# Pre-layernorm graph attention layer with residual, masked softmax over adjacency

A Trainium2 kernel in raw Bass, and a series of changes to it. Each change is traced through the code, then its result is given.

The first phase walks 64 tiles of 128 rows in eight groups: the Vector engine computes layernorm statistics, ACT applies scale, shift and Relu, and PE transposes each tile and multiplies it by `wx`, which also yields the two attention scores. The Vector engine adds `h` to `x` in `xg[s]`, and Pool stores that sum to `out`. The second phase runs eight blocks of 1024 rows over 64 column tiles: ACT and the Vector engine build masked softmax weights in `ring`, split into `p_hi` and `p_lo`, and PE accumulates them against `node_hi` and `node_lo` in eight PSUM banks. Each block is copied to `acc`, divided by its row sums and added to `out` by an accumulating DMA. All ordering between engines is by hand-counted semaphores, and `ring`, `w_buf`, `r_buf` and `acc` are reused between the phases.

## The reference

~~~python
import numpy as np
import jax
import jax.numpy as jnp
def _softmax(x, axis=-1):
    return jax.nn.softmax(x, axis=axis)
def _gelu(x):
    return jax.nn.gelu(x, approximate=True)
def _silu(x):
    return jax.nn.silu(x)
def _sigmoid(x):
    return jax.nn.sigmoid(x)
def _layernorm(x, axis=-1, eps=1e-5):
    m = jnp.mean(x, axis=axis, keepdims=True)
    v = jnp.var(x, axis=axis, keepdims=True)
    return (x - m) / jnp.sqrt(v + eps)
def _scatter_add(tgt, idx, src, axis=0):
    return tgt.at[idx].add(src)
def _segment_sum(src, seg, n):
    return jax.ops.segment_sum(src, seg, n)
kernel_name = 'mk_adj_preln_d1_adj_256_60d84c'
def setup_inputs(seed: int = 0):
    np.random.seed(seed)
    _w = jnp.asarray
    def _rec_inputs():
        import jax
        import jax.numpy as jnp
        _gk = jax.random.key(seed)
        x = -0.0005207 + 1.001 * jax.random.normal(jax.random.fold_in(_gk, 1), (8192, 256), jnp.float32)
        _a = jax.random.bernoulli(jax.random.fold_in(_gk, 2), 0.00390625, (8192, 8192))
        adj = _a.astype(jnp.int32)
        return x, adj
    x, adj = _rec_inputs()
    def _L0_gnn_setup():
        import jax, jax.numpy as jnp
        import numpy as np
        NEG_INF = -9000000000000000.0
        key = jax.random.key(seed)
        k1, k2, k3, k4 = jax.random.split(key, 4)
        N, F = (8192, 256)
        node = jax.random.normal(k1, (N, F), dtype=jnp.float32)
        adj = jax.random.randint(k2, (N, N), 0, 2, dtype=jnp.int32)
        W = jax.random.normal(k3, (F, F), dtype=jnp.float32) * (1.0 / np.sqrt(F))
        a = jax.random.normal(k4, (2 * F, 1), dtype=jnp.float32) * (1.0 / np.sqrt(F))
        return {'node': node, 'adj': adj, 'W': W, 'a': a}
    _L0_gnn_all = _L0_gnn_setup()
    _L0_gnn_in = {k: v for k, v in _L0_gnn_all.items() if k in ('W', 'a', )}
    del _L0_gnn_all
    return {
        "x": x,
        "adj": adj,
        "L0_gnn_W": _L0_gnn_in["W"],
        "L0_gnn_a": _L0_gnn_in["a"],
    }
def reference(x, adj, L0_gnn_W, L0_gnn_a):
    import jax
    import jax.numpy as jnp
    def _L0_gnn_ref(node, adj, W, a):
        import jax, jax.numpy as jnp
        import numpy as np
        NEG_INF = -9000000000000000.0
        h = node @ W
        Fdim = W.shape[0]
        s1 = h @ a[:Fdim, 0]
        s2 = h @ a[Fdim:, 0]
        e = jax.nn.leaky_relu(s1[:, None] + s2[None, :], negative_slope=0.01)
        e = jnp.where(adj > 0, e, jnp.float32(NEG_INF))
        att = jax.nn.softmax(e, axis=1)
        return h + att @ node
    h = jnp.maximum(_layernorm(x, axis=-1), 0.0)
    x = x + _L0_gnn_ref(h, adj, L0_gnn_W, L0_gnn_a)
    return x
_drawn_inputs = setup_inputs
def setup_inputs(seed=0):
    import zlib
    import numpy as np
    out = dict(_drawn_inputs(seed))
    spreads = {}
    factors = {}
    for name, (base, spread) in spreads.items():
        noise = np.random.default_rng([zlib.crc32(name.encode()), seed]).standard_normal(out[name].shape)
        drawn = base * np.exp(spread * noise) if base else spread * noise
        out[name] = jnp.asarray(drawn.astype(out[name].dtype))
    for name, factor in factors.items():
        out[name] = (out[name] * factor).astype(out[name].dtype)
    return out
~~~

## The kernel

This version passes the check below.

~~~python
from contextlib import ExitStack
import concourse.bass as bass
from concourse import mybir
P = 128
EPS = 1e-5
SLOPE = 0.01
TINY = 1e-30
ALU = mybir.AluOpType
ACT = mybir.ActivationFunctionType
AX_X = mybir.AxisListType.X
F32 = mybir.dt.float32
F32R = mybir.dt.float32r
I32 = mybir.dt.int32
def gat_layer(nc: bass.Bass, x: bass.AP, adj_t: bass.AP, w: bass.AP, a: bass.AP, out: bass.AP):
    N, F = x.shape
    T = N // P
    NB, _, _, IB = adj_t.shape
    TB = IB // P
    FD = F + 2
    KF = F // P
    G = 8
    XS = 4
    NI = T // G // XS
    U = 8
    Q = T // U
    HS = 4
    LS = 2
    assert TB == 8 and G * F == 2 * IB and Q >= 3
    x_t = x.rearrange("(t p) f -> p t f", p=P)
    out_t = out.rearrange("(t p) f -> p t f", p=P)
    adj_flat = adj_t.rearrange("b t p i -> p (b t) i")
    r_dram = nc.dram_tensor("r_rows", [T, P], F32, kind="Internal").ap()
    with ExitStack() as ctx:
        def sb(name, shape, dt):
            return ctx.enter_context(nc.sbuf_tensor(name, shape, dt))
        def sem(name):
            return ctx.enter_context(nc.semaphore(name))
        node_hi = sb("node_hi", [P, T, FD], F32R)
        node_lo = sb("node_lo", [P, T, F], F32R)
        ring = sb("ring", [P, U, IB], I32)
        w_buf = sb("w_buf", [P, LS, IB], F32)
        p_hi = sb("p_hi", [P, HS, IB], F32R)
        p_lo = sb("p_lo", [P, LS, IB], F32R)
        r_buf = sb("r_buf", [P, 2 * F + KF * FD], F32)
        acc = sb("acc", [P, TB, FD], F32)
        f1 = sb("f1", [P, T], F32)
        f2 = sb("f2", [P, T], F32)
        neg_f1 = sb("neg_f1", [P, T], F32)
        s_cols = sb("s_cols", [P, T, 2], F32)
        tmp = sb("tmp", [P, 2, T], F32)
        ident = sb("ident", [P, P], F32)
        s2_max = sb("s2_max", [P, 2], F32)
        stats = sb("stats", [P, G, 6], F32)
        nrm = sb("nrm", [P, 9, G], F32)
        denom = sb("denom", [P, 2, TB], F32)
        psum = ctx.enter_context(nc.psum_tensor("psum", [P, 8, 512], F32))
        ring_f = ring[:, :, :].bitcast(F32)
        ones = node_hi[:, :, F:FD]
        r_row = r_buf[:, 0:IB]
        xg = [ring_f[:, 2 * s:2 * s + 2, :].rearrange("p a (k f) -> p (a k) f", f=F) for s in range(XS)]
        node = [w_buf[:, :, :].rearrange("p a (k f) -> p (a k) f", f=F), acc[:, :, 0:F]]
        node_t = [r_buf[:, s * F:(s + 1) * F] for s in range(2)]
        wx = r_buf[:, 2 * F:2 * F + KF * FD].rearrange("p (k n) -> p k n", k=KF)
        a_row = acc[:, 0:2, 0:F]
        products = w_buf[:, 0, :].rearrange("p (n f) -> p n f", f=F)
        r_turned = acc[0:T, 0, 0:P]
        mean_diff, mean_sum, squares, var_eps, std, rs0, newton, rstd, shift = (nrm[:, n, :] for n in range(9))
        s1, s2 = s_cols[:, :, 0], s_cols[:, :, 1]
        x_loaded = [sem(f"x_loaded{s}") for s in range(XS)]
        xh_stored = [sem(f"xh_stored{s}") for s in range(XS)]
        weights_loaded = sem("weights_loaded")
        ident_ready = sem("ident_ready")
        ones_ready = sem("ones_ready")
        wx_ready = sem("wx_ready")
        stats_done = sem("stats_done")
        moments_done = sem("moments_done")
        var_ready = sem("var_ready")
        std_ready = sem("std_ready")
        newton_done = sem("newton_done")
        norm_ready = sem("norm_ready")
        node_ready = sem("node_ready")
        hi_ready = sem("hi_ready")
        lo_ready = sem("lo_ready")
        turned = sem("turned")
        node_t_ready = sem("node_t_ready")
        h_ready = sem("h_ready")
        h_used = sem("h_used")
        s2_max_ready = sem("s2_max_ready")
        c_ready = sem("c_ready")
        arguments_ready = sem("arguments_ready")
        exps_ready = sem("exps_ready")
        factors_ready = sem("factors_ready")
        r_ready = sem("r_ready")
        r_stored = sem("r_stored")
        row_loaded = sem("row_loaded")
        adj_loaded = [sem(f"adj_loaded{u}") for u in range(U // 2)]
        w_ready = sem("w_ready")
        t_ready = sem("t_ready")
        p_hi_ready = sem("p_hi_ready")
        p_lo_ready = sem("p_lo_ready")
        step_done = sem("step_done")
        acc_ready = sem("acc_ready")
        acc_free = sem("acc_free")
        denom_done = sem("denom_done")
        scaled = sem("scaled")
        out_added = sem("out_added")
        block = ctx.enter_context(nc.Block())
        @block.sync
        def _(sp):
            sp.dma_start(wx[:, :, 0:F], w.rearrange("(k p) n -> p k n", p=P)).then_inc(weights_loaded, 16)
            sp.dma_start(a_row, a.rearrange("(s n) o -> (s n o)", s=2).partition_broadcast(P)
                         .rearrange("p (s n) -> p s n", s=2)).then_inc(weights_loaded, 16)
            with sp.Fori(0, NI) as i:
                for s in range(XS):
                    sp.wait_ge(xh_stored[s], 16 * i)
                    sp.dma_start(xg[s], x_t[:, bass.ts(i * XS + s, G), :]).then_inc(x_loaded[s], 16)
            for u in range(U // 2):
                sp.wait_ge(xh_stored[u], 16 * NI)
                sp.dma_start(ring[:, 2 * u:2 * u + 2, :], adj_flat[:, 2 * u:2 * u + 2, :]).then_inc(adj_loaded[u], 16)
                if u == 0:
                    sp.wait_ge(acc_free, TB)
                    sp.dma_start(r_dram, r_turned).then_inc(r_stored, 16)
            with sp.Fori(1, NB * Q) as n:
                for u in range(U // 2):
                    sp.wait_ge(p_lo_ready, n * U + (2 * u + 2 - U))
                    sp.dma_start(ring[:, 2 * u:2 * u + 2, :],
                                 adj_flat[:, bass.ts(n * (U // 2) + u, 2), :]).then_inc(adj_loaded[u], 16)
        @block.gpsimd
        def _(pool):
            nc.gpsimd.memset(ident[:, :], 0.0).then_inc(ident_ready, 1)
            pool.wait_ge(ident_ready, 1)
            nc.gpsimd.affine_select(out=ident[:, :], in_=ident[:, :], compare_op=ALU.not_equal, fill=1.0, base=0,
                                    pattern=[[-1, P]], channel_multiplier=1).then_inc(ident_ready, 1)
            nc.gpsimd.memset(ones.bitcast(F32), 1.0).then_inc(ones_ready, 1)
            with pool.Fori(0, NI) as i:
                for s in range(XS):
                    pool.wait_ge(h_used, (i * XS + s + 1) * G)
                    pool.dma_start(out_t[:, bass.ts(i * XS + s, G), :], xg[s]).then_inc(xh_stored[s], 16)
            pool.wait_ge(s2_max_ready, 1)
            nc.gpsimd.partition_all_reduce(s2_max[:, 1:2], s2_max[:, 0:1], P, bass.bass_isa.ReduceOp.max)\
                .then_inc(c_ready, 1)
            def load_row(b):
                pool.dma_start(r_row, r_dram.rearrange("t p -> (t p)")[bass.ts(b, IB)].partition_broadcast(P))\
                    .then_inc(row_loaded, 16)
            def add_out(b):
                pool.wait_ge(scaled, b + 1)
                pool.dma_start(out_t[:, bass.ts(b, TB), :], acc[:, :, 0:F], accum_op=ALU.add).then_inc(out_added, 16)
            pool.wait_ge(r_stored, 16)
            for s in range(XS):
                pool.wait_ge(xh_stored[s], 16 * NI)
            load_row(0)
            with pool.Fori(0, NB - 1) as b:
                pool.wait_ge(w_ready, (b + 1) * T)
                load_row(b + 1)
                add_out(b)
            add_out(NB - 1)
            pool.wait_ge(out_added, 16 * NB)
        @block.scalar
        def _(act):
            act.wait_ge(wx_ready, KF * 2)
            with act.Fori(0, NI) as i:
                for s in range(XS):
                    g = i * XS + s
                    act.wait_ge(var_ready, g + 1)
                    nc.scalar.activation(std, var_eps, ACT.Sqrt).then_inc(std_ready, 1)
                    act.wait_ge(norm_ready, g + 1)
                    for k in range(G):
                        nc.scalar.activation(node[s % 2][:, k, :], xg[s][:, k, :], ACT.Relu, bias=shift[:, k:k + 1],
                                             scale=rstd[:, k:k + 1]).then_inc(node_ready, 1)
                    act.wait_ge(node_ready, (g + 1) * G)
                    nc.scalar.activation(node_hi[:, bass.ts(g, G), 0:F], node[s % 2], ACT.Copy).then_inc(hi_ready, 1)
                    for k in range(G):
                        act.wait_ge(turned, g * G + k + 1)
                        act.wait_ge(h_ready, g * G + k - 1 if s or k else g * G)
                        nc.scalar.activation(node_t[k % 2], psum[:, k % 2, 0:F], ACT.Copy).then_inc(node_t_ready, 1)
            act.wait_ge(arguments_ready, 2)
            nc.scalar.activation(f1[:, :], tmp[:, 0, :], ACT.Exp).then_inc(exps_ready, 1)
            nc.scalar.activation(f2[:, :], tmp[:, 0, :], ACT.Exp, scale=SLOPE).then_inc(exps_ready, 1)
            nc.scalar.activation(s_cols[:, :, 0], tmp[:, 1, :], ACT.Exp, scale=SLOPE - 1.0).then_inc(exps_ready, 1)
            act.wait_ge(factors_ready, 3)
            def weights(step, jt, k, free=True):
                if free:
                    act.wait_ge(t_ready, step - 1)
                nc.scalar.activation(w_buf[:, k % LS, :], r_row, ACT.Relu, bias=neg_f1[:, bass.ts(jt, 1)],
                                     scale=f2[:, bass.ts(jt, 1)]).then_inc(w_ready, 1)
            def high(step, k, free=True):
                act.wait_ge(t_ready, step + 1)
                if free:
                    act.wait_ge(step_done, step - (HS - 1))
                nc.scalar.activation(p_hi[:, k % HS, :], ring_f[:, k, :], ACT.Relu).then_inc(p_hi_ready, 1)
            def take_out(b):
                for it in range(TB):
                    if it < TB - 1:
                        act.wait_ge(acc_ready, b * (TB - 1) + it + 1)
                    else:
                        act.wait_ge(step_done, (b + 1) * T)
                    if it == 0:
                        act.wait_ge(out_added, 16 * b)
                    nc.scalar.activation(acc[:, it, :], psum[:, it, 0:FD], ACT.Copy).then_inc(acc_free, 1)
            def block_of_rows(b, first):
                act.wait_ge(row_loaded, 16 * (b + 1))
                weights(b * T, 0, 0, not first)
                for k in range(U):
                    weights(b * T + k + 1, k + 1, k + 1, not first or k >= 1)
                    high(b * T + k, k, not first or k >= HS)
                    if k == 1 and not first:
                        take_out(b - 1)
                with act.Fori(1, Q - 1) as q:
                    for k in range(U):
                        weights(b * T + q * U + k + 1, q * U + k + 1, k + 1)
                        high(b * T + q * U + k, k)
                for k in range(U):
                    if k < U - 1:
                        weights(b * T + (T - U) + k + 1, T - U + k + 1, k + 1)
                    high(b * T + (T - U) + k, k)
            block_of_rows(0, True)
            with act.Fori(1, NB) as b:
                block_of_rows(b, False)
            take_out(NB - 1)
        @block.vector
        def _(dve):
            dve.wait_ge(weights_loaded, 32)
            for k in range(KF):
                for s in range(2):
                    nc.vector.tensor_tensor_reduce(out=products[:, 2 * k + s, :], in0=wx[:, k, 0:F], in1=a_row[:, s, :], scale=1.0,
                                                   scalar=0.0, op0=ALU.mult, op1=ALU.add,
                                                   accum_out=wx[:, k, F + s:F + s + 1]).then_inc(wx_ready, 1)
            with dve.Fori(0, NI) as i:
                for s in range(XS):
                    g = i * XS + s
                    dve.wait_ge(x_loaded[s], 16 * (i + 1))
                    for k in range(G):
                        last = nc.vector.bn_stats(stats[:, k, :], xg[s][:, k, :])
                    last.then_inc(stats_done, 1)
                    dve.wait_ge(stats_done, g + 1)
                    nc.vector.tensor_tensor(mean_diff, stats[:, :, 1], stats[:, :, 4], ALU.subtract)
                    nc.vector.tensor_tensor(mean_sum, stats[:, :, 1], stats[:, :, 4], ALU.add)
                    nc.vector.tensor_tensor(squares, stats[:, :, 2], stats[:, :, 5], ALU.add).then_inc(moments_done, 1)
                    dve.wait_ge(moments_done, g * 2 + 1)
                    nc.vector.tensor_scalar(squares, squares, 1.0 / F, EPS, ALU.mult, ALU.add)
                    nc.vector.scalar_tensor_tensor(out=mean_diff, in0=mean_diff, scalar=0.25, in1=mean_diff,
                                                   op0=ALU.mult, op1=ALU.mult).then_inc(moments_done, 1)
                    dve.wait_ge(moments_done, g * 2 + 2)
                    nc.vector.tensor_tensor(var_eps, squares, mean_diff, ALU.add).then_inc(var_ready, 1)
                    dve.wait_ge(std_ready, g + 1)
                    nc.vector.reciprocal(rs0, std).then_inc(newton_done, 1)
                    dve.wait_ge(newton_done, g * 5 + 1)
                    nc.vector.tensor_tensor(newton, rs0, rs0, ALU.mult).then_inc(newton_done, 1)
                    dve.wait_ge(newton_done, g * 5 + 2)
                    nc.vector.tensor_tensor(newton, newton, var_eps, ALU.mult).then_inc(newton_done, 1)
                    dve.wait_ge(newton_done, g * 5 + 3)
                    nc.vector.tensor_scalar(newton, newton, -0.5, 1.5, ALU.mult, ALU.add).then_inc(newton_done, 1)
                    dve.wait_ge(newton_done, g * 5 + 4)
                    nc.vector.tensor_tensor(rstd, rs0, newton, ALU.mult).then_inc(newton_done, 1)
                    dve.wait_ge(newton_done, g * 5 + 5)
                    nc.vector.scalar_tensor_tensor(out=shift, in0=mean_sum, scalar=-0.5, in1=rstd, op0=ALU.mult,
                                                   op1=ALU.mult).then_inc(norm_ready, 1)
                    dve.wait_ge(hi_ready, g + 1)
                    nc.vector.tensor_tensor(node_lo[:, bass.ts(g, G), :], node[s % 2],
                                            node_hi[:, bass.ts(g, G), 0:F].bitcast(F32), ALU.subtract)\
                        .then_inc(lo_ready, 1)
                    for k in range(G):
                        dve.wait_ge(h_ready, g * G + k + 1)
                        nc.vector.tensor_copy(s_cols[:, bass.ts(g * G + k, 1), :].rearrange("p o s -> p (o s)"),
                                              psum[:, 4 + k % 4, F:FD])
                        nc.vector.tensor_tensor(xg[s][:, k, :], psum[:, 4 + k % 4, 0:F], xg[s][:, k, :], ALU.add)\
                            .then_inc(h_used, 1)
            dve.wait_ge(h_used, T)
            nc.vector.tensor_reduce(s2_max[:, 0:1], s2, AX_X, ALU.max).then_inc(s2_max_ready, 1)
            dve.wait_ge(c_ready, 1)
            nc.vector.tensor_scalar(tmp[:, 0, :], s2, s2_max[:, 1:2], None, ALU.subtract).then_inc(arguments_ready, 1)
            nc.vector.tensor_scalar(tmp[:, 1, :], s1, s2_max[:, 1:2], 0.0, ALU.add, ALU.max)\
                .then_inc(arguments_ready, 1)
            dve.wait_ge(exps_ready, 3)
            nc.vector.tensor_scalar(neg_f1[:, :], f1[:, :], -0.5, None, ALU.mult).then_inc(factors_ready, 1)
            nc.vector.tensor_scalar(f2[:, :], f2[:, :], 0.5, None, ALU.mult).then_inc(factors_ready, 1)
            nc.vector.tensor_scalar(f1[:, :], f1[:, :], 0.5, None, ALU.mult).then_inc(factors_ready, 1)
            dve.wait_ge(r_ready, 1)
            nc.vector.tensor_copy(r_turned, psum[0:T, 0, 0:P]).then_inc(acc_free, TB)
            dve.wait_ge(factors_ready, 3)
            def masked(step, jt, k, loaded):
                dve.wait_ge(w_ready, step + 1)
                if k % 2 == 0:
                    dve.wait_ge(adj_loaded[k // 2], loaded)
                nc.vector.scalar_tensor_tensor(out=ring_f[:, k, :], in0=w_buf[:, k % LS, :],
                                               scalar=f1[:, bass.ts(jt, 1)], in1=ring[:, k, :], op0=ALU.add,
                                               op1=ALU.min).then_inc(t_ready, 1)
            def low(step, k, free=True):
                dve.wait_ge(p_hi_ready, step + 1)
                if free:
                    dve.wait_ge(step_done, step - (LS - 1))
                nc.vector.scalar_tensor_tensor(out=p_lo[:, k % LS, :], in0=ring_f[:, k, :], scalar=0.0,
                                               in1=p_hi[:, k % HS, :].bitcast(F32), op0=ALU.max, op1=ALU.subtract)\
                    .then_inc(p_lo_ready, 1)
            def normalise(b):
                dve.wait_ge(acc_free, (b + 2) * TB)
                nc.vector.tensor_scalar(denom[:, 0, :], acc[:, :, F], TINY, None, ALU.max).then_inc(denom_done, 1)
                dve.wait_ge(denom_done, 2 * b + 1)
                nc.vector.reciprocal(denom[:, 1, :], denom[:, 0, :]).then_inc(denom_done, 1)
                dve.wait_ge(denom_done, 2 * b + 2)
                for it in range(TB):
                    last = nc.vector.tensor_scalar(acc[:, it, 0:F], acc[:, it, 0:F], denom[:, 1, it:it + 1], None,
                                                   ALU.mult)
                last.then_inc(scaled, 1)
            def block_of_rows(b, first):
                masked(b * T, 0, 0, 16 * (b * Q + 1))
                for k in range(U):
                    turn = b * Q + (2 if k == U - 1 else 1)
                    masked(b * T + k + 1, k + 1, (k + 1) % U, 16 * turn)
                    low(b * T + k, k, not first or k >= LS)
                    if k == 3 and not first:
                        normalise(b - 1)
                with dve.Fori(1, Q - 1) as q:
                    for k in range(U):
                        turn = b * Q + q + (2 if k == U - 1 else 1)
                        masked(b * T + q * U + k + 1, q * U + k + 1, (k + 1) % U, 16 * turn)
                        low(b * T + q * U + k, k)
                for k in range(U):
                    if k < U - 1:
                        masked(b * T + (T - U) + k + 1, T - U + k + 1, k + 1, 16 * (b * Q + Q))
                    low(b * T + (T - U) + k, k)
            block_of_rows(0, True)
            with dve.Fori(1, NB) as b:
                block_of_rows(b, False)
            normalise(NB - 1)
        @block.tensor
        def _(pe):
            pe.wait_ge(ident_ready, 2)
            pe.wait_ge(wx_ready, KF * 2)
            def turn_tile(g, s, k):
                pe.wait_ge(node_ready, g * G + k + 1)
                for kf in range(KF):
                    last = nc.tensor.transpose(psum[:, k % 2, kf * P:(kf + 1) * P],
                                               node[s % 2][:, k, kf * P:(kf + 1) * P], ident[:, :])
                last.then_inc(turned, 1)
            with pe.Fori(0, NI) as i:
                for s in range(XS):
                    g = i * XS + s
                    turn_tile(g, s, 0)
                    for k in range(G):
                        if k < G - 1:
                            turn_tile(g, s, k + 1)
                        pe.wait_ge(node_t_ready, g * G + k + 1)
                        pe.wait_ge(h_used, g * G + k - 3 if s or k >= 3 else g * G)
                        for kf in range(KF):
                            last = nc.tensor.matmul(psum[:, 4 + k % 4, 0:FD], node_t[k % 2][:, kf * P:(kf + 1) * P],
                                                    wx[:, kf, :], start=(kf == 0), stop=(kf == KF - 1))
                        last.then_inc(h_ready, 1)
            pe.wait_ge(exps_ready, 3)
            nc.tensor.transpose(psum[0:T, 0, 0:P], s_cols[:, :, 0], ident[:, :]).then_inc(r_ready, 1)
            pe.wait_ge(ones_ready, 1)
            pe.wait_ge(lo_ready, T // G)
            def step(b, n, jt, k, first=False, last_step=False):
                hi, lo = (v[:, bass.ts(jt, 1), :].rearrange("p o f -> p (o f)") for v in (node_hi, node_lo))
                pe.wait_ge(p_hi_ready, n + 1)
                for it in range(TB):
                    if first:
                        pe.wait_ge(acc_free, b * TB + it + 1)
                    p = p_hi[:, k % HS, it * P:(it + 1) * P]
                    nc.tensor.matmul(psum[:, it, 0:FD], p, hi, start=first, stop=False)
                    nc.tensor.matmul(psum[:, it, 0:F], p, lo, start=False, stop=False)
                pe.wait_ge(p_lo_ready, n + 1)
                for it in range(TB):
                    mm = nc.tensor.matmul(psum[:, it, 0:FD], p_lo[:, k % LS, it * P:(it + 1) * P], hi, start=False,
                                          stop=last_step)
                    if it == TB - 1:
                        mm.then_inc(step_done, 1)
                    elif last_step:
                        mm.then_inc(acc_ready, 1)
            with pe.Fori(0, NB) as b:
                for k in range(U):
                    step(b, b * T + k, k, k, first=(k == 0))
                with pe.Fori(1, Q - 1) as q:
                    for k in range(U):
                        step(b, b * T + q * U + k, q * U + k, k)
                for k in range(U):
                    step(b, b * T + (T - U) + k, T - U + k, k, last_step=(k == U - 1))
def kernel(x, adj, L0_gnn_W, L0_gnn_a):
    import numpy as np
    import concourse.bacc as bacc
    from concourse.bass_utils import run_bass_kernel_spmd
    nodes, feats = x.shape
    block_rows = 1024
    nb, t = nodes // block_rows, nodes // P
    arrays = {
        "x": np.ascontiguousarray(x),
        "adj_t": np.ascontiguousarray(np.asarray(adj).reshape(nb, block_rows, t, P).transpose(0, 2, 3, 1)),
        "w": np.ascontiguousarray(L0_gnn_W),
        "a": np.ascontiguousarray(L0_gnn_a),
    }
    nc = bacc.Bacc("TRN2", target_bir_lowering=False, num_devices=1)
    args = [nc.dram_tensor(name, v.shape, mybir.dt.from_np(v.dtype), kind="ExternalInput").ap()
            for name, v in arrays.items()]
    out = nc.dram_tensor("out", (nodes, feats), F32, kind="ExternalOutput").ap()
    gat_layer(nc, *args, out)
    r = run_bass_kernel_spmd(nc, [arrays], core_ids=[0])
    return r.results[0]["out"]
~~~

## The check

Each version is built for the chip and then run in the instruction-level simulator with its race detector on. The run must end, and the outputs must be finite and agree with the reference within bounds. A version can fail by a data race (a PSUM bank conflict among them), a semaphore race, a deadlock, NaN or inf, wrong values, a read of memory that it has not written, or a refusal by the build. The simulator fills memory that was never written with NaN and refuses most reads of bytes that still belong to an earlier tile.

## Change 1, to the kernel above

This one passes the check and is taken as given; a later change starts from it.

~~~diff
--- before.py
+++ after.py
@@ -91,7 +91,6 @@
         exps_ready = sem("exps_ready")
         factors_ready = sem("factors_ready")
         r_ready = sem("r_ready")
-        r_stored = sem("r_stored")
         row_loaded = sem("row_loaded")
         adj_loaded = [sem(f"adj_loaded{u}") for u in range(U // 2)]
         w_ready = sem("w_ready")
@@ -103,7 +102,7 @@
         acc_free = sem("acc_free")
         denom_done = sem("denom_done")
         scaled = sem("scaled")
-        out_added = sem("out_added")
+        acc_stored = sem("acc_stored")
         block = ctx.enter_context(nc.Block())
         @block.sync
         def _(sp):
@@ -117,9 +116,6 @@
             for u in range(U // 2):
                 sp.wait_ge(xh_stored[u], 16 * NI)
                 sp.dma_start(ring[:, 2 * u:2 * u + 2, :], adj_flat[:, 2 * u:2 * u + 2, :]).then_inc(adj_loaded[u], 16)
-                if u == 0:
-                    sp.wait_ge(acc_free, TB)
-                    sp.dma_start(r_dram, r_turned).then_inc(r_stored, 16)
             with sp.Fori(1, NB * Q) as n:
                 for u in range(U // 2):
                     sp.wait_ge(p_lo_ready, n * U + (2 * u + 2 - U))
@@ -144,8 +140,10 @@
                     .then_inc(row_loaded, 16)
             def add_out(b):
                 pool.wait_ge(scaled, b + 1)
-                pool.dma_start(out_t[:, bass.ts(b, TB), :], acc[:, :, 0:F], accum_op=ALU.add).then_inc(out_added, 16)
-            pool.wait_ge(r_stored, 16)
+                pool.dma_start(out_t[:, bass.ts(b, TB), :], acc[:, :, 0:F], accum_op=ALU.add).then_inc(acc_stored, 16)
+            pool.wait_ge(acc_free, TB)
+            pool.dma_start(r_dram, r_turned).then_inc(acc_stored, 16)
+            pool.wait_ge(acc_stored, 16)
             for s in range(XS):
                 pool.wait_ge(xh_stored[s], 16 * NI)
             load_row(0)
@@ -154,7 +152,7 @@
                 load_row(b + 1)
                 add_out(b)
             add_out(NB - 1)
-            pool.wait_ge(out_added, 16 * NB)
+            pool.wait_ge(acc_stored, 16 * (NB + 1))
         @block.scalar
         def _(act):
             act.wait_ge(wx_ready, KF * 2)
@@ -171,7 +169,6 @@
                     nc.scalar.activation(node_hi[:, bass.ts(g, G), 0:F], node[s % 2], ACT.Copy).then_inc(hi_ready, 1)
                     for k in range(G):
                         act.wait_ge(turned, g * G + k + 1)
-                        act.wait_ge(h_ready, g * G + k - 1 if s or k else g * G)
                         nc.scalar.activation(node_t[k % 2], psum[:, k % 2, 0:F], ACT.Copy).then_inc(node_t_ready, 1)
             act.wait_ge(arguments_ready, 2)
             nc.scalar.activation(f1[:, :], tmp[:, 0, :], ACT.Exp).then_inc(exps_ready, 1)
@@ -195,7 +192,7 @@
                     else:
                         act.wait_ge(step_done, (b + 1) * T)
                     if it == 0:
-                        act.wait_ge(out_added, 16 * b)
+                        act.wait_ge(acc_stored, 16 * (b + 1))
                     nc.scalar.activation(acc[:, it, :], psum[:, it, 0:FD], ACT.Copy).then_inc(acc_free, 1)
             def block_of_rows(b, first):
                 act.wait_ge(row_loaded, 16 * (b + 1))
@@ -341,7 +338,8 @@
                         if k < G - 1:
                             turn_tile(g, s, k + 1)
                         pe.wait_ge(node_t_ready, g * G + k + 1)
-                        pe.wait_ge(h_used, g * G + k - 3 if s or k >= 3 else g * G)
+                        if k >= 4:
+                            pe.wait_ge(h_used, g * G + k - 3)
                         for kf in range(KF):
                             last = nc.tensor.matmul(psum[:, 4 + k % 4, 0:FD], node_t[k % 2][:, kf * P:(kf + 1) * P],
                                                     wx[:, kf, :], start=(kf == 0), stop=(kf == KF - 1))
~~~

## Change 2, to the kernel above

~~~diff
--- before.py
+++ after.py
@@ -341,7 +341,8 @@
                         if k < G - 1:
                             turn_tile(g, s, k + 1)
                         pe.wait_ge(node_t_ready, g * G + k + 1)
-                        pe.wait_ge(h_used, g * G + k - 3 if s or k >= 3 else g * G)
+                        if k >= 4:
+                            pe.wait_ge(h_used, g * G + k - 3)
                         for kf in range(KF):
                             last = nc.tensor.matmul(psum[:, 4 + k % 4, 0:FD], node_t[k % 2][:, kf * P:(kf + 1) * P],
                                                     wx[:, kf, :], start=(kf == 0), stop=(kf == KF - 1))
~~~

This change makes PE wait on `h_used` only for tiles with `k >= 4`, removing that wait for the first four tiles of each group. Two things are to be checked: whether other waits order the previous group's Vector reads of `psum[:, 4 + k % 4]` before the matmuls with `k < 4`, and whether `g * G + k - 3` covers the last reader of the bank for `k >= 4`.

For `k < 4`, bank `4 + k` last held tile `k + 4` of group `g - 1`, read by the Vector engine's `tensor_copy` and `tensor_tensor`. Before these matmuls PE passes `pe.wait_ge(node_ready, g * G + k + 1)` in `turn_tile`. ACT raises that count only after `act.wait_ge(norm_ready, g + 1)`, and `norm_ready` comes from a Vector instruction queued behind every read of group `g - 1`. The Trainium skill ("PSUM — Partial Sum Buffer") states that the Vector engine's queue is strict FIFO, and waits on `stats_done`, `moments_done` and `newton_done` stand between. The reads are over. In group 0 these banks have no earlier occupant.

For `k >= 4`, bank `4 + k % 4` last held tile `k - 4` of the same group. Each tile raises `h_used` once, on the `tensor_tensor` that follows its `tensor_copy`, so tile `k - 4` brings the count to `g * G + k - 3`: 8g + 1 for `k` = 4, 8g + 4 for `k` = 7. PE issued that tile's matmuls earlier, so the count is reachable.

Verdict: it passes the check.

Result: the version passed the check.

## Change 3, to the kernel above

~~~diff
--- before.py
+++ after.py
@@ -51,7 +51,8 @@
         ident = sb("ident", [P, P], F32)
         s2_max = sb("s2_max", [P, 2], F32)
         stats = sb("stats", [P, G, 6], F32)
-        nrm = sb("nrm", [P, 9, G], F32)
+        mv = sb("mv", [P, G, 2], F32)
+        nrm = sb("nrm", [P, 6, G], F32)
         denom = sb("denom", [P, 2, TB], F32)
         psum = ctx.enter_context(nc.psum_tensor("psum", [P, 8, 512], F32))
         ring_f = ring[:, :, :].bitcast(F32)
@@ -62,9 +63,9 @@
         node_t = [r_buf[:, s * F:(s + 1) * F] for s in range(2)]
         wx = r_buf[:, 2 * F:2 * F + KF * FD].rearrange("p (k n) -> p k n", k=KF)
         a_row = acc[:, 0:2, 0:F]
-        products = w_buf[:, 0, :].rearrange("p (n f) -> p n f", f=F)
+        product = w_buf[:, 0, 0:F]
         r_turned = acc[0:T, 0, 0:P]
-        mean_diff, mean_sum, squares, var_eps, std, rs0, newton, rstd, shift = (nrm[:, n, :] for n in range(9))
+        var_eps, std, rs0, newton, rstd, shift = (nrm[:, n, :] for n in range(6))
         s1, s2 = s_cols[:, :, 0], s_cols[:, :, 1]
         x_loaded = [sem(f"x_loaded{s}") for s in range(XS)]
         xh_stored = [sem(f"xh_stored{s}") for s in range(XS)]
@@ -131,7 +132,7 @@
             pool.wait_ge(ident_ready, 1)
             nc.gpsimd.affine_select(out=ident[:, :], in_=ident[:, :], compare_op=ALU.not_equal, fill=1.0, base=0,
                                     pattern=[[-1, P]], channel_multiplier=1).then_inc(ident_ready, 1)
-            nc.gpsimd.memset(ones.bitcast(F32), 1.0).then_inc(ones_ready, 1)
+            nc.gpsimd.memset(ones, 1.0).then_inc(ones_ready, 1)
             with pool.Fori(0, NI) as i:
                 for s in range(XS):
                     pool.wait_ge(h_used, (i * XS + s + 1) * G)
@@ -222,7 +223,7 @@
             dve.wait_ge(weights_loaded, 32)
             for k in range(KF):
                 for s in range(2):
-                    nc.vector.tensor_tensor_reduce(out=products[:, 2 * k + s, :], in0=wx[:, k, 0:F], in1=a_row[:, s, :], scale=1.0,
+                    nc.vector.tensor_tensor_reduce(out=product, in0=wx[:, k, 0:F], in1=a_row[:, s, :], scale=1.0,
                                                    scalar=0.0, op0=ALU.mult, op1=ALU.add,
                                                    accum_out=wx[:, k, F + s:F + s + 1]).then_inc(wx_ready, 1)
             with dve.Fori(0, NI) as i:
@@ -233,15 +234,11 @@
                         last = nc.vector.bn_stats(stats[:, k, :], xg[s][:, k, :])
                     last.then_inc(stats_done, 1)
                     dve.wait_ge(stats_done, g + 1)
-                    nc.vector.tensor_tensor(mean_diff, stats[:, :, 1], stats[:, :, 4], ALU.subtract)
-                    nc.vector.tensor_tensor(mean_sum, stats[:, :, 1], stats[:, :, 4], ALU.add)
-                    nc.vector.tensor_tensor(squares, stats[:, :, 2], stats[:, :, 5], ALU.add).then_inc(moments_done, 1)
-                    dve.wait_ge(moments_done, g * 2 + 1)
-                    nc.vector.tensor_scalar(squares, squares, 1.0 / F, EPS, ALU.mult, ALU.add)
-                    nc.vector.scalar_tensor_tensor(out=mean_diff, in0=mean_diff, scalar=0.25, in1=mean_diff,
-                                                   op0=ALU.mult, op1=ALU.mult).then_inc(moments_done, 1)
-                    dve.wait_ge(moments_done, g * 2 + 2)
-                    nc.vector.tensor_tensor(var_eps, squares, mean_diff, ALU.add).then_inc(var_ready, 1)
+                    for k in range(G):
+                        last = nc.vector.bn_aggr(mv[:, k, :], stats[:, k, :])
+                    last.then_inc(moments_done, 1)
+                    dve.wait_ge(moments_done, g + 1)
+                    nc.vector.tensor_scalar(var_eps, mv[:, :, 1], EPS, None, ALU.add).then_inc(var_ready, 1)
                     dve.wait_ge(std_ready, g + 1)
                     nc.vector.reciprocal(rs0, std).then_inc(newton_done, 1)
                     dve.wait_ge(newton_done, g * 5 + 1)
@@ -253,7 +250,7 @@
                     dve.wait_ge(newton_done, g * 5 + 4)
                     nc.vector.tensor_tensor(rstd, rs0, newton, ALU.mult).then_inc(newton_done, 1)
                     dve.wait_ge(newton_done, g * 5 + 5)
-                    nc.vector.scalar_tensor_tensor(out=shift, in0=mean_sum, scalar=-0.5, in1=rstd, op0=ALU.mult,
+                    nc.vector.scalar_tensor_tensor(out=shift, in0=mv[:, :, 0], scalar=-1.0, in1=rstd, op0=ALU.mult,
                                                    op1=ALU.mult).then_inc(norm_ready, 1)
                     dve.wait_ge(hi_ready, g + 1)
                     nc.vector.tensor_tensor(node_lo[:, bass.ts(g, G), :], node[s % 2],
~~~

This change computes mean and variance with `bn_aggr` into `mv`, gives the four `tensor_tensor_reduce` calls one shared `product` output, and fills `ones` without the `F32` bitcast. Two things are to be checked: whether the successive writes of `product` are ordered as the race detector requires, and whether `memset` accepts the `F32R` view `ones` and writes 1.0 there.

`product` is `w_buf[:, 0, 0:F]`, and the loops over `k` and `s` send four `tensor_tensor_reduce` calls to it. Each call raises `wx_ready`, but the Vector engine does not wait on it between calls, so the second write of those 256 columns is unordered against the first. That breaks the race detector's rule. Nothing reads `product` and the four `accum_out` columns differ, so a chip's `wx` would be unharmed.

`node_hi` is declared `F32R`, and `ones` is its slice `node_hi[:, :, F:FD]`. In `nc.gpsimd.memset(ones, 1.0)` the output is therefore float32r, a dtype that a memset instruction cannot write. The value 1.0 and the address play no part; the dtype alone decides.

The build looks at that dtype while it traces `@block.gpsimd`, which stands ahead of `@block.vector`, and tracing comes before any simulated instruction. The `memset` line is therefore met first, the shared `product` never executes, and the build refuses the kernel.

Verdict: the build refuses it.

Result: the version was refused by the build.

~~~text
AssertionError: memset: ap has dtype dt.float32r, which MEMSET cannot write (the compiler back end fails NEFF generation with NCC_IXCG864, an ISA check); memset a float32 bitcast of the access pattern instead, ap.bitcast(dt.float32), which fills it with the constant's float32 bits (a float32r matmul truncates the low 12 mantissa bits of whatever the tile holds)
  line 392, in kernel: gat_layer(nc, *args, out)
  line 129, in gat_layer: @block.gpsimd
  line 135, in _: nc.gpsimd.memset(ones, 1.0).then_inc(ones_ready, 1)
~~~

## Change 4, on top of change 1

This one passes the check and is taken as given; a later change starts from it.

~~~diff
--- before.py
+++ after.py
@@ -109,7 +109,9 @@
             sp.dma_start(wx[:, :, 0:F], w.rearrange("(k p) n -> p k n", p=P)).then_inc(weights_loaded, 16)
             sp.dma_start(a_row, a.rearrange("(s n) o -> (s n o)", s=2).partition_broadcast(P)
                          .rearrange("p (s n) -> p s n", s=2)).then_inc(weights_loaded, 16)
-            with sp.Fori(0, NI) as i:
+            for s in range(XS):
+                sp.dma_start(xg[s], x_t[:, s * G:(s + 1) * G, :]).then_inc(x_loaded[s], 16)
+            with sp.Fori(1, NI) as i:
                 for s in range(XS):
                     sp.wait_ge(xh_stored[s], 16 * i)
                     sp.dma_start(xg[s], x_t[:, bass.ts(i * XS + s, G), :]).then_inc(x_loaded[s], 16)
~~~

## Change 5, on top of change 4

~~~diff
--- before.py
+++ after.py
@@ -340,8 +340,7 @@
                         if k < G - 1:
                             turn_tile(g, s, k + 1)
                         pe.wait_ge(node_t_ready, g * G + k + 1)
-                        if k >= 4:
-                            pe.wait_ge(h_used, g * G + k - 3)
+                        pe.wait_ge(h_used, g * G + k - 3 if s or k >= 3 else g * G)
                         for kf in range(KF):
                             last = nc.tensor.matmul(psum[:, 4 + k % 4, 0:FD], node_t[k % 2][:, kf * P:(kf + 1) * P],
                                                     wx[:, kf, :], start=(kf == 0), stop=(kf == KF - 1))
~~~

This change makes PE wait on `h_used` before every tile's matmuls again, with the threshold chosen by `s` and `k`. Two things are to be checked: whether each threshold can be reached from matmuls that PE has already issued, and whether it covers the Vector reads of the tile that last occupied `psum[:, 4 + k % 4]`, including across group boundaries.

Number the tiles n = `g * G + k`. Before tile n's matmuls PE has issued those of tiles 0 to n - 1. The ordinary threshold is n - 3, which asks the Vector engine to finish tiles 0 to n - 4. For `s` = 0 and `k` below 3 the threshold is `g * G`, all tiles of the preceding groups, whose matmuls are issued too; at `g` = 0 it is 0 and passes at once. The Vector engine's step for a tile waits for that tile's own `h_ready`, never for a later matmul, so every threshold can be reached and no circle forms.

The bank is `4 + k % 4`, and `G` = 8 is a multiple of 4, so tile n's bank last held tile n - 4, across group boundaries as well. `h_used` rises once per tile, on the `tensor_tensor` queued after the same tile's `tensor_copy`, so n - 3 covers both reads of tile n - 4. For `s` = 0 and `k` below 3, `g * G` exceeds n - 3 and covers more. Tiles 0 to 3 have no earlier occupant to protect.

Verdict: it passes the check.

Result: the version passed the check.

## Change 6, to the kernel above

~~~diff
--- before.py
+++ after.py
@@ -62,7 +62,7 @@
         node_t = [r_buf[:, s * F:(s + 1) * F] for s in range(2)]
         wx = r_buf[:, 2 * F:2 * F + KF * FD].rearrange("p (k n) -> p k n", k=KF)
         a_row = acc[:, 0:2, 0:F]
-        products = w_buf[:, 0, :].rearrange("p (n f) -> p n f", f=F)
+        product = w_buf[:, 0, 0:F]
         r_turned = acc[0:T, 0, 0:P]
         mean_diff, mean_sum, squares, var_eps, std, rs0, newton, rstd, shift = (nrm[:, n, :] for n in range(9))
         s1, s2 = s_cols[:, :, 0], s_cols[:, :, 1]
@@ -222,7 +222,7 @@
             dve.wait_ge(weights_loaded, 32)
             for k in range(KF):
                 for s in range(2):
-                    nc.vector.tensor_tensor_reduce(out=products[:, 2 * k + s, :], in0=wx[:, k, 0:F], in1=a_row[:, s, :], scale=1.0,
+                    nc.vector.tensor_tensor_reduce(out=product, in0=wx[:, k, 0:F], in1=a_row[:, s, :], scale=1.0,
                                                    scalar=0.0, op0=ALU.mult, op1=ALU.add,
                                                    accum_out=wx[:, k, F + s:F + s + 1]).then_inc(wx_ready, 1)
             with dve.Fori(0, NI) as i:
~~~

This change sends the elementwise output of all four `tensor_tensor_reduce` calls to one `product` region of `w_buf` instead of four separate ones. Two things are to be checked: whether the repeated writes of `product`, with no wait between them, are ordered as the race detector requires, and whether `wx_ready` still holds back the first write of `node[0]` into the same bytes until all four have finished.

`product` is `w_buf[:, 0, 0:F]`, and the loops over `k` in 0, 1 and `s` in 0, 1 issue four `tensor_tensor_reduce` calls whose `out` is those same 256 columns. The only wait ahead of them is `dve.wait_ge(weights_loaded, 32)`. Each call ends in `.then_inc(wx_ready, 1)`, but the Vector engine itself never waits on `wx_ready`. When the call with `k` = 0, `s` = 1 writes `product`, no wait has shown that the call with `k` = 0, `s` = 0 is finished. Sitting on one queue is not a wait, so this is an unsynchronized write after write on `w_buf`, at the very first pair.

`node[0]` is a view of `w_buf`. ACT begins with `act.wait_ge(wx_ready, KF * 2)`, a threshold of 4 against four increments, so its first Relu into `node[0]` follows all four calls. That place holds.

Nothing reads `product`, and the sums go to four separate `accum_out` columns, so a chip would not be harmed. The detector's rule is broken all the same.

Verdict: it fails with a data race.

Result: the version failed with a data race.

~~~text
RaceCondition: Single-core race (core 0)
WRITE(w_buf) without proper synchronization with prior op WRITE(w_buf) which is DVE instruction #1, but this WRITE is only synchronized with DVE instructions through #0.
Prior Instruction I-1068 : DVE TENSOR_TENSOR_REDUCE wait:S[weights_loaded]>=32 out=[dt.float32@w_buf_set:[[2048, 128], [1, 256]], dt.float32@r_buf_set+768:[[1028, 128], [1, 1]]] in=[dt.float32@r_buf_set+512:[[1028, 128], [1, 256]], dt.float32@acc_set:[[2064, 128], [1, 256]], 0, 1] isa_opcode=174 verify=True op_name=TENSOR_TENSOR_REDUCE rd1_en=True subdim=0 shape=CustomDveShape.TTSS imm2=0.0 row=1 perf_max=0 stateful=False 
[cut]
~~~

## Change 7, to the kernel above

~~~diff
--- before.py
+++ after.py
@@ -171,7 +171,6 @@
                     nc.scalar.activation(node_hi[:, bass.ts(g, G), 0:F], node[s % 2], ACT.Copy).then_inc(hi_ready, 1)
                     for k in range(G):
                         act.wait_ge(turned, g * G + k + 1)
-                        act.wait_ge(h_ready, g * G + k - 1 if s or k else g * G)
                         nc.scalar.activation(node_t[k % 2], psum[:, k % 2, 0:F], ACT.Copy).then_inc(node_t_ready, 1)
             act.wait_ge(arguments_ready, 2)
             nc.scalar.activation(f1[:, :], tmp[:, 0, :], ACT.Exp).then_inc(exps_ready, 1)
~~~

This change removes ACT's `h_ready` wait before it copies a turned tile from `psum` into `node_t[k % 2]`. Two things are to be checked: whether `turned` reaching `g * G + k + 1` implies that the matmuls reading the previous contents of `node_t[k % 2]` have finished, and whether the same ordering holds for `k` of 0 and 1, whose previous readers belong to the preceding group.

`node_t[k % 2]` is the stationary operand of tile `k`'s matmuls, so its previous readers for `k >= 2` are the matmuls of tile `k - 2`. In the PE loop, iteration `k - 1` issues `turn_tile(g, s, k)` and only then its own matmuls; tile `k - 2`'s matmuls belong to the iteration before. They therefore precede tile `k`'s two transposes, the last of which raises `turned` to `g * G + k + 1`. A transpose is itself a matmul, and the Trainium skill ("PSUM — Partial Sum Buffer") states that MATMULs start and complete in program order. When ACT passes `act.wait_ge(turned, g * G + k + 1)`, the old readers have finished.

For `k` = 0 the readers are tile 6 of group `g - 1`, and for `k` = 1 tile 7. `turn_tile(g, s, 0)` is issued after that group's whole loop, and `turn_tile(g, s, 1)` after it, so both sets of matmuls come first again. In group 0 the two halves have no earlier reader. The removed `h_ready` wait repeated an order that `turned` already gives.

Verdict: it passes the check.

Result: the version passed the check.

## Change 8, to the kernel above

~~~diff
--- before.py
+++ after.py
@@ -131,7 +131,7 @@
             pool.wait_ge(ident_ready, 1)
             nc.gpsimd.affine_select(out=ident[:, :], in_=ident[:, :], compare_op=ALU.not_equal, fill=1.0, base=0,
                                     pattern=[[-1, P]], channel_multiplier=1).then_inc(ident_ready, 1)
-            nc.gpsimd.memset(ones.bitcast(F32), 1.0).then_inc(ones_ready, 1)
+            nc.gpsimd.memset(ones, 1.0).then_inc(ones_ready, 1)
             with pool.Fori(0, NI) as i:
                 for s in range(XS):
                     pool.wait_ge(h_used, (i * XS + s + 1) * G)
~~~

This change passes `ones` to the Pool `memset` in its own `F32R` dtype instead of through a bitcast to `F32`. Two things are to be checked: whether the build accepts a `memset` whose output is `F32R`, and whether the two columns `node_hi[:, :, F:FD]` then hold exactly 1.0 for the matmuls that accumulate the row sums.

`node_hi` is declared `sb("node_hi", [P, T, FD], F32R)`, and `ones` is `node_hi[:, :, F:FD]`, so without the bitcast the output of `nc.gpsimd.memset(ones, 1.0)` has dtype float32r. Elsewhere the kernel's `F32R` buffers are written as results of ACT and Vector arithmetic: `ACT.Copy` into `node_hi`, `ACT.Relu` into `p_hi`, a subtraction into `node_lo` and `p_lo`. A memset is a constant fill, and the instruction cannot write float32r. The rule concerns the dtype of the access pattern alone, whatever the value, and it is applied while `@block.gpsimd` is traced. The build stops at this line.

The fill covers `T * 2` = 128 elements per partition, and PE reads them as columns 256 and 257 of `hi` after `pe.wait_ge(ones_ready, 1)`. That ordering is intact, and 1.0 has a mantissa of zeros, so a reduced-mantissa format would hold it exactly. The value is not the obstacle: no program is produced that could store it.

Verdict: the build refuses it.

Result: the version was refused by the build.

~~~text
AssertionError: memset: ap has dtype dt.float32r, which MEMSET cannot write (the compiler back end fails NEFF generation with NCC_IXCG864, an ISA check); memset a float32 bitcast of the access pattern instead, ap.bitcast(dt.float32), which fills it with the constant's float32 bits (a float32r matmul truncates the low 12 mantissa bits of whatever the tile holds)
  line 395, in kernel: gat_layer(nc, *args, out)
  line 128, in gat_layer: @block.gpsimd
  line 134, in _: nc.gpsimd.memset(ones, 1.0).then_inc(ones_ready, 1)
~~~
